# A change to a kernel

A Trainium2 kernel in raw Bass. Each change is traced through the code before it is run; then its result is given, and at the end why.

## The inputs

From the reference program:

~~~python
kernel_name = 'mk_gnn_preln_d2_gnn_r8_8ed162'
~~~

The reference program's inputs, by name, type and shape:

~~~text
x: float32 [12500, 32]
src: int32 [412500]
dst: int32 [412500]
edge_attr_4: float32 [412500, 4]
edge_attr_8: float32 [412500, 8]
L0_gnn_W: float32 [64, 32]
L0_gnn_b: float32 [32]
L1_gnn_W1: float32 [8, 64]
L1_gnn_b1: float32 [64]
L1_gnn_W2: float32 [64, 64]
L1_gnn_b2: float32 [64]
L1_gnn_W3: float32 [64, 256]
L1_gnn_b3: float32 [256]
L1_gnn_Ws: float32 [8, 8]
L1_gnn_Wv: float32 [8, 8]
~~~

## The kernel

This version passes the check below. Parts that the changes do not touch are left out, as marked.

~~~python
import concourse.bass as bass
from concourse import mybir
from contextlib import ExitStack
N = 12500
E = 412500
F = 32
MUL = 8
HR = 64
NB = 8
NTP = 4 * MUL * MUL
EPS = 1e-5
P = 128
C = 12
CHUNK = P * C
S = -(-E // CHUNK)
TWICE = S * CHUNK - E
MASKED = TWICE // C
assert TWICE % C == 0 and S % 2 == 1
PAIRS = C // 2
W = 56
NWIN = -(-N // W)
NPAD = N + W
GRP = 4
NG = C // GRP
B = MUL * MUL
TW = 7 * B
NP = 125
NJ = N // NP
QB = P // F
NQ = NJ // QB
QN = N // QB
JB = 15
JC = 4
def cut(n, wide):
    return [slice(a, min(n, a + wide)) for a in range(0, n, wide)]
def pieces(blocks, lasts):
    firsts = [0] + [last + 1 for last in lasts[:-1]]
    return [(last, slice(blocks[first].start, blocks[last].stop)) for first, last in zip(firsts, lasts)]
NORM_BLOCKS = [cut(NJ, NJ // 2), cut(NJ, JB)]
H_BLOCKS = [[-(-(q + 1) * NQ // (blocks[0].stop)) for q in range(QB)] for blocks in NORM_BLOCKS]
SUM_BLOCKS = cut(NQ, JC)
OUT_PIECES = pieces(SUM_BLOCKS, [3, 5, 6])
blocks_before = [0, len(NORM_BLOCKS[0]), len(NORM_BLOCKS[0]) + len(NORM_BLOCKS[1])]
K_ID, K_IOTA, K_COMB, K_THR = 0, P, P + W, P + W + 2 * F
K_ALL = K_THR + NWIN
def constants():
# ... lines 47 to 50 left out
    scale = 1.0 / np.sqrt(2.0 * MUL) / np.sqrt(16.0)
# ... lines 52 to 63 left out
def walk(eng, passes, step, at_start=None, at_end=None):
    even, odd = (S + 1) // 2, S // 2
    with eng.Fori(0, passes) as r:
        if at_start is not None:
            at_start(r)
        step(r=r, n=r * S, s=0, slot=0, use=r * even, then=r * odd)
        step(r=r, n=r * S + 1, s=1, slot=1, use=r * odd, then=r * even + 1)
        with eng.Fori(0, (S - 3) // 2) as i:
            step(r=r, n=r * S + i * 2 + 2, s=i * 2 + 2, slot=0, use=r * even + i + 1, then=r * odd + i + 1)
            step(r=r, n=r * S + i * 2 + 3, s=i * 2 + 3, slot=1, use=r * odd + i + 1, then=r * even + i + 2)
        step(r=r, n=r * S + (S - 1), s=S - 1, slot=0, use=r * even + (even - 1), then=None)
        if at_end is not None:
            at_end(r)
def is_early(s):
    return isinstance(s, int) and s < 2
def is_last(s):
    return isinstance(s, int) and s == S - 1
def edges_of(s, a):
    if isinstance(s, int):
        rows = a[min(s * CHUNK, E - CHUNK):min(s * CHUNK, E - CHUNK) + CHUNK]
    else:
        rows = a[bass.ds(s * CHUNK, CHUNK)]
    if len(rows.shape) == 1:
        return rows.rearrange("(p c) -> p c", c=C)
    return rows.rearrange("(p c) k -> p (c k)", c=C)
def gnn(nc, x, src, dst, ea4, ea8, w0, b0, w1, b1, w2, b2, w3, b3, ws, wv, consts, out):
    f32, i32 = mybir.dt.float32, mybir.dt.int32
    ALU, ACT, AX = mybir.AluOpType, mybir.ActivationFunctionType, mybir.AxisListType
    with ExitStack() as ctx:
        ctx.enter_context(nc.allow_non_contiguous_dma(reason="the small weights and tables, once"))
        def sb(name, shape, dt=f32):
            return ctx.enter_context(nc.sbuf_tensor(name, shape, dt))
        def sem(name):
            return ctx.enter_context(nc.semaphore(name))
# ... lines 98 to 100 left out
        stat = sb("stat", [P, 3, NJ])
        eps_sb = sb("eps_sb", [P, 1])
# ... lines 103 to 122 left out
        sh_sb = sb("sh_sb", [P, 2, C, 4])
# ... lines 124 to 126 left out
        rows = sb("rows", [P, 2, C, 2 * F])
# ... lines 128 to 131 left out
        coef = shared[:, 0:n_coef].rearrange("p (a c g u) -> p a c g u", a=2, c=C, g=3)
        coef_v = shared[:, n_coef:2 * n_coef].rearrange("p (a c i u) -> p a c i u", a=2, c=C, i=3)
        dots = shared[:, 2 * n_coef:].rearrange("p (c u i) -> p c u i", c=C, i=3)
# ... lines 135 to 145 left out
        w1_sb = sb("w1_sb", [C * NB, PAIRS, P])
# ... lines 147 to 154 left out
        ps = ctx.enter_context(nc.psum_tensor("ps", [P, 8, 512], f32))
        PS_IN, PS_H = 6, 7
        PS_SUM, PS_TURN, COMB = 6, 7, 2 * P
        h_dram = [nc.dram_tensor(f"h{k}_dram", [N, F], f32, kind="Internal").ap() for k in range(2)]
        act2_dram = nc.dram_tensor("act2_dram", [S, HR, PAIRS, 2, P], f32, kind="Internal").ap()
        low_dram = nc.dram_tensor("low_dram", [3 * P], f32, kind="Internal").ap()
        span_dram = nc.dram_tensor("span_dram", [3 * P], f32, kind="Internal").ap()
        quartered = sem("quartered")
        zeroed, consts_set, agg_zeroed = sem("zeroed"), sem("consts_set"), sem("agg_zeroed")
        x_in, k_in, weights_in, dst_in = sem("x_in"), sem("k_in"), sem("weights_in"), sem("dst_in")
        prep, ones = sem("prep"), sem("ones")
        spans, spans_out, spans_in = sem("spans"), sem("spans_out"), sem("spans_in")
        tables = sem("tables")
        centred, squared, spread, rooted, inverted = (sem(t) for t in ("centred", "squared", "spread", "rooted", "inverted"))
        h_ready, h_out = sem("h_ready"), sem("h_out")
        turned, hT_ready, self_ready, self_used = sem("turned"), sem("hT_ready"), sem("self_ready"), sem("self_used")
        summed, node_step, out_ready, out_sent = sem("summed"), sem("node_step"), sem("out_ready"), sem("out_sent")
        class Layer:
            def __init__(self, k):
                self.done = sem(f"done{k}")
                self.src_in = [sem(f"src_in{k}{a}") for a in range(2)]
                self.dst_in = [sem(f"dst_in{k}{a}") for a in range(2)]
                self.rad_in = [sem(f"rad_in{k}{a}") for a in range(2)]
                self.rows_in = [sem(f"rows_in{k}{a}") for a in range(2)]
                self.based = sem(f"based{k}")
                self.masked = sem(f"masked{k}")
                self.onehot = sem(f"onehot{k}")
                self.scattered = sem(f"scattered{k}")
                self.added = sem(f"added{k}")
                self.tick = sem(f"tick{k}")
                self.shifted = sem(f"shifted{k}")
        L0, L1 = Layer(0), Layer(1)
        turned_in, radT_done = sem("turned_in"), sem("radT_done")
        hid1, act1_done, hid2, act2_done = sem("hid1"), sem("act1_done"), sem("hid2"), sem("act2_done")
        scaled, dotted, coef_done = sem("scaled"), sem("dotted"), sem("coef_done")
        act2_out = [sem(f"act2_out{a}") for a in range(2)]
        act2_in = [sem(f"act2_in{a}") for a in range(2)]
        copied, sums_turned = sem("copied"), sem("sums_turned")
        turned_copied, combined = sem("turned_copied"), sem("combined")
        tpw, prod_a, prod_b, reduced, feats = sem("tpw"), sem("prod_a"), sem("prod_b"), sem("reduced"), sem("feats")
        block = ctx.enter_context(nc.Block())
        NW = QB * 5 + 2 + C + 2 * 3 + 2
        full = 2 * P
        def by_quarters(t):
            return t.rearrange("p (q j) f -> p q j f", q=QB)
        def by_node(t):
            return t.rearrange("(q p j) f -> p q j f", q=QB, j=NQ)
        def nodes_of(j):
            first = (j // NQ) * QN + j % NQ
            return slice(first, first + NQ * (NP - 1) + 1, NQ)
        def hidden_of(s):
            at = act2_dram[s:s + 1] if isinstance(s, int) else act2_dram[bass.ds(s, 1)]
            return at.rearrange("a h q b e -> h (a q) b e")
        @block.sync
        def _(sp):
            sp.dma_start(dst_two, dst[0:full * CHUNK].rearrange("(q p e) -> p q e", q=2, e=CHUNK)).then_inc(dst_in, 16)
            sp.dma_start(dst_rest[0:S - 1 - full], dst[full * CHUNK:(S - 1) * CHUNK].rearrange("(p e) -> p e", e=CHUNK)).then_inc(dst_in, 16)
            sp.dma_start(dst_rest[S - 1 - full:S - full], dst[E - CHUNK:E].rearrange("(p e) -> p e", e=CHUNK)).then_inc(dst_in, 16)
            sp.dma_start(by_quarters(x_sb[0:NP]), by_node(x)).then_inc(x_in, 16)
            sp.dma_start(k_sb[:], consts).then_inc(k_in, 16)
            sp.wait_ge(zeroed, 1)
            for q in range(QB):
                sp.dma_start(w_self0[q * F:q * F + F, q * F:q * F + F], w0[0:F]).then_inc(weights_in, 16)
                sp.dma_start(w_self1[q * F:q * F + MUL, q * F:q * F + MUL], ws).then_inc(weights_in, 16)
                for i in range(3):
                    at = q * F + MUL + i
                    sp.dma_start(w_self1[at:at + 3 * MUL - 2:3, at:at + 3 * MUL - 2:3], wv).then_inc(weights_in, 16)
            sp.dma_start(w_mean[64:64 + F, 0:F], w0[F:2 * F]).then_inc(weights_in, 16)
            sp.dma_start(bias0[:], b0.unsqueeze(0).broadcast_to([P, F])).then_inc(weights_in, 16)
            def write_h(k):
                for q in range(QB):
                    sp.wait_ge(h_ready, blocks_before[k] + H_BLOCKS[k][q])
                    sp.dma_start(by_node(h_dram[k])[:, q], by_quarters(h_sb[0:NP])[:, q]).then_inc(h_out, 16)
            sp.wait_ge(spans, 6)
            sp.dma_start(low_dram.rearrange("(q p) -> p q", q=3), low[:]).then_inc(spans_out, 16)
            sp.dma_start(span_dram.rearrange("(q p) -> p q", q=3), span[:]).then_inc(spans_out, 16)
            sp.wait_ge(spans_out, 32)
            sp.dma_start(base0[:], low_dram[0:S].unsqueeze(0).broadcast_to([P, S])).then_inc(spans_in, 16)
            sp.dma_start(span_row[:], span_dram.unsqueeze(0)).then_inc(spans_in, 16)
            write_h(0)
            sp.wait_ge(tables, 1)
            passes = sp.value_load(npass[0:1, 0:1], min_val=1, max_val=NWIN)
            def load0(r, n, s, slot, use, then):
                sp.wait_ge(L0.added, n + 1)
                sp.dma_start(src_sb[:, slot], edges_of(s, src)).then_inc(L0.src_in[slot], 16)
                sp.dma_start(dst_sb[:, slot], edges_of(s, dst)).then_inc(L0.dst_in[slot], 16)
                sp.dma_start(rad_sb[:, slot], edges_of(s, ea8)).then_inc(L0.rad_in[slot], 16)
            walk(sp, passes, load0)
            write_h(1)
            sp.wait_ge(act2_out[0], passes * (32 * ((S + 1) // 2)) + 32)
            sp.sem_inc(L1.tick)
            sp.wait_ge(act2_out[1], passes * (32 * (S // 2)) + 32)
            sp.sem_inc(L1.tick)
            def load1(r, n, s, slot, use, then):
                sp.wait_ge(scaled, n + 1)
                sp.dma_start(src_sb[:, slot], edges_of(s, src)).then_inc(L1.src_in[slot], 16)
                sp.wait_ge(tpw, n * NG + NG)
                sp.dma_start(act2_1[0:HR, slot], hidden_of(s).rearrange("h q b e -> h (q b e)")).then_inc(act2_in[slot], 16)
                sp.wait_ge(feats, n * NG + NG)
                sp.dma_start(dst_sb[:, slot], edges_of(s, dst)).then_inc(L1.dst_in[slot], 16)
                sp.dma_start(sh_sb[:, slot].rearrange("p c k -> p (c k)"), edges_of(s, ea4)).then_inc(L1.dst_in[slot], 16)
            walk(sp, passes, load1)
            for i, (last, js) in enumerate(OUT_PIECES):
                sp.wait_ge(out_ready, last + 1)
                sp.dma_start(by_node(out)[:, :, js], by_quarters(x_sb[0:NP])[:, :, js]).then_inc(out_sent, 16)
            sp.wait_ge(out_sent, 16 * len(OUT_PIECES))
        @block.gpsimd
        def _(pool):
            for t in (w_self0, w_self1, w_mean, w1_sb, w2_sb, w3_sb):
                nc.gpsimd.memset(t[:], 0.0)
            nc.gpsimd.memset(eps_sb[:], EPS)
            nc.gpsimd.memset(rows[:, :, :, F:2 * F], 0.0).then_inc(zeroed, 1)
            pool.wait_ge(zeroed, 1)
            nc.gpsimd.memset(w_mean[96:97, F:F + 1], 1.0).then_inc(zeroed, 1)
            pool.wait_ge(zeroed, 2)
            nc.gpsimd.memset(rows[:, :, :, F:F + 1], 1.0).then_inc(consts_set, 1)
            nc.gpsimd.memset(agg[:], 0.0).then_inc(agg_zeroed, 1)
            nc.gpsimd.memset(sums_sb[:], 0.0)
            for t in prod:
                nc.gpsimd.memset(t[:, :, 6 * MUL:B], 0.0).then_inc(consts_set, 1)
            pool.wait_ge(tables, 1)
            passes = pool.value_load(npass[0:1, 0:1], min_val=1, max_val=NWIN)
            for k, L in enumerate((L0, L1)):
                pool.wait_ge(h_out, 16 * QB * (k + 1))
                pool.sem_inc(L.tick)
                def gather(r, n, s, slot, use, then):
                    pool.wait_ge(L.src_in[slot], use * 16 + 16)
                    pool.sem_inc(L.tick)
                    if k == 0:
                        pool.wait_ge(L.scattered, n + 1)
                        pool.sem_inc(L.tick)
                    else:
                        pool.wait_ge(scaled, n + 1)
                        pool.sem_inc(L.tick)
                        pool.wait_ge(dotted, n + 1)
                        pool.sem_inc(L.tick)
                    for c in range(C):
                        pool.indirect_dma_start(
                            out=rows[:, slot, c, 0:F], out_offset=None, in_=h_dram[k],
                            in_offset=bass.IndirectOffsetOnAxis(ap=src_sb[:, slot, c:c + 1], axis=0),
                            bounds_check=N - 1, oob_is_err=False).then_inc(L.rows_in[slot], 16)
                walk(pool, passes, gather)
        @block.scalar
        def _(act):
            act.wait_ge(zeroed, 1)
            for c in range(C):
                act.dma_start(w1_sb[c * NB:c * NB + NB, c // 2, (c % 2) * HR:(c % 2) * HR + HR], w1).then_inc(weights_in, 16)
            for a in range(2):
                half = slice(a * HR, a * HR + HR)
                act.dma_start(w2_sb[half, half], w2).then_inc(weights_in, 16)
                act.dma_start(b1_sb[half], b1.unsqueeze(1)).then_inc(weights_in, 16)
                act.dma_start(b2_sb[half], b2.unsqueeze(1)).then_inc(weights_in, 16)
            act.dma_start(w3_raw[0:HR], w3).then_inc(weights_in, 16)
            act.dma_start(w3_raw[HR:HR + 1], b3.unsqueeze(0)).then_inc(weights_in, 16)
            def norm_help(k):
                for b, js in enumerate(NORM_BLOCKS[k]):
                    m = blocks_before[k] + b
                    act.wait_ge(centred, 2 * m + 2)
                    nc.scalar.activation(squares[0:NP, js], h_sb[0:NP, js], ACT.Square).then_inc(squared, 1)
                    act.wait_ge(spread, m + 1)
                    nc.scalar.activation(stat[0:NP, 2, js], stat[0:NP, 1, js], ACT.Sqrt, bias=eps_sb[0:NP, 0:1],
                                         scale=1.0 / F).then_inc(rooted, 1)
            def self_help(k):
                for q in range(NQ):
                    act.wait_ge(turned, k * NQ + q + 1)
                    if q + k * NQ >= 2:
                        act.wait_ge(self_ready, k * NQ + q - 1)
                    nc.scalar.activation(hT[:, q % 2], ps[:, q % 2, 0:NP], ACT.Copy).then_inc(hT_ready, 1)
            norm_help(0)
            self_help(0)
# ... lines 325 to 328 left out
            passes = act.value_load(npass[0:1, 0:1], min_val=1, max_val=NWIN)
            def mlp(r, n, s, slot, use, then):
                act.wait_ge(turned_in, n + 1)
                nc.scalar.activation(radT, ps[0:C * NB, PS_IN, 384:512], ACT.Copy).then_inc(radT_done, 1)
                for half in range(2):
                    act.wait_ge(hid1, n * 2 + (half + 1))
# ... lines 335 to 337 left out
                    if half == 0:
                        act.wait_ge(act2_out[slot], use * 32 + 32)
                    nc.scalar.activation(act2[:, slot, half * 3 * P:(half + 1) * 3 * P], ps[:, PS_H, 0:384],
                                         ACT.Silu, bias=b2_sb[:, 0:1]).then_inc(act2_done, 1)
                act.wait_ge(act2_done, n * 2 + 3)
                for b in range(2):
                    act.dma_start(hidden_of(s)[:, :, b], act2[b * HR:(b + 1) * HR, slot].rearrange("h (q e) -> h q e", e=P)
                                  ).then_inc(act2_out[slot], 16)
            act.sem_inc(scaled, 2)
            act.sem_inc(copied, 1)
            walk(act, passes, mlp)
            act.wait_ge(act2_out[0], passes * (32 * ((S + 1) // 2)) + 32)
            act.sem_inc(L1.tick)
            act.wait_ge(act2_out[1], passes * (32 * (S // 2)) + 32)
            act.sem_inc(L1.tick)
            zero, one = ident[HR:P, 0:1], ident[HR:HR + 1, HR:HR + 1]
            flat = hidden[:].rearrange("p a e -> p (a e)")
            nc.scalar.activation(flat[HR:P], zero.broadcast_to([P - HR, 2 * C * P]), ACT.Copy).then_inc(ones, 1)
            act.wait_ge(ones, 1)
            nc.scalar.activation(flat[HR:HR + 1], one.broadcast_to([1, 2 * C * P]), ACT.Copy).then_inc(ones, 1)
            norm_help(1)
            self_help(1)
            def copy_sums(n):
                act.wait_ge(L1.scattered, n * NG + 3 * NG)
                nc.scalar.activation(sums_sb[0:W], ps[0:W, PS_SUM, 0:4 * B], ACT.Copy).then_inc(copied, 1)
            def copy_turned(n):
                act.wait_ge(sums_turned, n + 1)
                act.wait_ge(combined, n + 1)
                nc.scalar.activation(turned_sb[:], ps[:, PS_TURN, 0:2 * P].rearrange("p (k e) -> p k e", k=2)[:, :, 0:W],
                                     ACT.Copy).then_inc(turned_copied, 1)
            def scale(r, n, s, slot, use, then):
                act.wait_ge(L1.rows_in[slot], use * (16 * C) + 16 * C)
                act.wait_ge(L1.dst_in[slot], use * 32 + 32)
                act.wait_ge(prod_b, n * NG + NG)
                nc.scalar.activation(coef[:, slot, :, 0], rows[:, slot, :, 0:MUL], ACT.Copy)
                for c in range(C):
                    nc.scalar.activation(coef[:, slot, c, 1], rows[:, slot, c, 0:MUL], ACT.Copy,
                                         scale=sh_sb[:, slot, c, 0:1])
                    last_scale = nc.scalar.activation(
                        coef_v[:, slot, c], rows[:, slot, c, MUL:F].rearrange("p (u i) -> p i u", i=3), ACT.Copy,
                        scale=sh_sb[:, slot, c, 0:1])
                    if c == 3 and not is_early(s):
                        copy_sums(n - 2)
                last_scale.then_inc(scaled, 1)
                if not is_early(s):
                    copy_turned(n - 2)
                if is_last(s):
                    copy_sums(n - 1)
                    copy_turned(n - 1)
                    copy_sums(n)
                    copy_turned(n)
            walk(act, passes, scale)
            act.wait_ge(L1.done, passes)
            nc.scalar.activation(quarters[(QB - 1) * F:], agg1[:, (QB - 1) * QN:N], ACT.Copy).then_inc(quartered, 1)
        @block.vector
        def _(dve):
            dve.sem_inc(L0.added, 2)
            dve.sem_inc(L1.added, 1)
            dve.sem_inc(feats, 2 * NG)
            dve.sem_inc(prod_b, 2 * NG)
            dve.sem_inc(dotted, 2)
            def centre(k, b):
                js, m = NORM_BLOCKS[k][b], blocks_before[k] + b
                xv, hv, total = x_sb[0:NP, js], h_sb[0:NP, js], stat[0:NP, 0, js]
                nc.vector.tensor_reduce(total, xv, AX.X, ALU.add).then_inc(centred, 1)
                dve.wait_ge(centred, 2 * m + 1)
                nc.vector.scalar_tensor_tensor(out=hv, in0=total.unsqueeze(2).broadcast_to([NP, js.stop - js.start, F]),
                                               scalar=-1.0 / F, in1=xv, op0=ALU.mult, op1=ALU.add).then_inc(centred, 1)
            def sum_squares(k, b):
                js, m = NORM_BLOCKS[k][b], blocks_before[k] + b
                dve.wait_ge(squared, m + 1)
                nc.vector.tensor_reduce(stat[0:NP, 1, js], squares[0:NP, js], AX.X, ALU.add).then_inc(spread, 1)
            def divide(k, b):
                js, m = NORM_BLOCKS[k][b], blocks_before[k] + b
                hv, inverse = h_sb[0:NP, js], stat[0:NP, 0, js]
                dve.wait_ge(rooted, m + 1)
                nc.vector.reciprocal(inverse, stat[0:NP, 2, js]).then_inc(inverted, 1)
                dve.wait_ge(inverted, m + 1)
                nc.vector.scalar_tensor_tensor(out=hv, in0=hv, scalar=0.0, in1=inverse.unsqueeze(2).broadcast_to([NP, js.stop - js.start, F]),
                                               op0=ALU.max, op1=ALU.mult).then_inc(h_ready, 1)
            def own_part(k):
                for q in range(NQ):
                    dve.wait_ge(self_ready, k * NQ + q + 1)
                    js = slice(q * QB, q * QB + QB)
                    got = ps[0:NP, 2 + q % 2, 0:P].rearrange("p (j f) -> p j f", f=F)
                    add = bias0[0:NP].unsqueeze(1).broadcast_to([NP, QB, F]) if k == 0 else x_sb[0:NP, js]
                    nc.vector.tensor_tensor(lin_sb[0:NP, js], got, add, ALU.add).then_inc(self_used, 1)
            def reach(chunks, columns, edges):
                nc.vector.tensor_reduce(low[chunks, columns], edges, AX.X, ALU.min).then_inc(spans, 1)
                nc.vector.tensor_reduce(span[chunks, columns], edges, AX.X, ALU.max).then_inc(spans, 1)
# ... lines 428 to 441 left out
            dve.wait_ge(spans_in, 32)
            nc.vector.tensor_reduce(widest[:, 0:1], span_row[:], AX.X, ALU.max).then_inc(prep, 1)
            dve.wait_ge(prep, 1)
            dve.wait_ge(k_in, 16)
            nc.vector.tensor_scalar(over[:], k_sb[0:1, K_THR:K_THR + NWIN], widest[:, 0:1], None, ALU.is_le).then_inc(prep, 1)
            dve.wait_ge(prep, 2)
            nc.vector.tensor_reduce(widest[:, 1:2], over[:], AX.X, ALU.add).then_inc(prep, 1)
            dve.wait_ge(prep, 3)
            nc.vector.tensor_scalar(npass[:], widest[:, 1:2], 1.0, None, ALU.add).then_inc(prep, 1)
            nc.vector.tensor_copy(base_at[:], base0[0:1]).then_inc(prep, 1)
            nc.vector.tensor_copy(base[:], base0[:]).then_inc(prep, 1)
            dve.wait_ge(prep, 6)
            dve.sem_inc(tables)
            dve.wait_ge(weights_in, 16 * NW)
            nc.vector.tensor_scalar(w_self1[:], w_self1[:], MUL ** -0.5, None, ALU.mult).then_inc(prep, 1)
            for g, own in enumerate((2, 0, 1, 3)):
                nc.vector.tensor_copy(w3_sb[0:HR + 1, g * B:(g + 1) * B].rearrange("p (w u) -> p w u", w=MUL),
                                      w3_raw[:, own * B:(own + 1) * B].rearrange("p (u w) -> p w u", w=MUL)).then_inc(prep, 1)
            dve.wait_ge(prep, 11)
            own_part(0)
            passes = dve.value_load(npass[0:1, 0:1], min_val=1, max_val=NWIN)
            iota = k_sb[:, K_IOTA:K_IOTA + W].unsqueeze(1).broadcast_to([P, C, W])
            def one_hot(L, r, n, s, slot, between=None):
                start = base[:, s:s + 1] if isinstance(s, int) else base[:, bass.ds(s, 1)]
                nc.vector.tensor_tensor(local[:], dst_sb[:, slot], start.broadcast_to([P, C]), ALU.subtract).then_inc(L.based, 1)
                if between is not None:
                    between()
                dve.wait_ge(L.based, n + 1)
                if is_last(s):
                    nc.vector.memset(local[0:MASKED], -1.0).then_inc(L.masked, 1)
                    dve.wait_ge(L.masked, r + 1)
                nc.vector.tensor_tensor(onehot[:, slot], iota, local[:].unsqueeze(2).broadcast_to([P, C, W]),
                                        ALU.is_equal).then_inc(L.onehot, 1)
            def window(s):
                at = base_at[0:1, s:s + 1] if isinstance(s, int) else base_at[0:1, bass.ds(s, 1)]
                return dve.value_load(at, min_val=0, max_val=N)
            def next_windows(L, each, credit):
                def at_end(r):
                    dve.wait_ge(L.added, (r + 1) * (S * each) + credit)
                    nc.vector.tensor_scalar(base[:], base[:], float(W), None, ALU.add).then_inc(L.shifted, 1)
                    dve.wait_ge(L.shifted, r * 2 + 1)
                    nc.vector.tensor_scalar(base_at[:], base[0:1], float(N), None, ALU.min).then_inc(L.shifted, 1)
                    dve.wait_ge(L.shifted, r * 2 + 2)
                    dve.sem_inc(L.done)
                return at_end
            dve.wait_ge(agg_zeroed, 1)
            def sum_rows(r, n, s, slot, use, then):
                dve.wait_ge(L0.dst_in[slot], use * 16 + 16)
                dve.wait_ge(L0.scattered, n + 1)
                one_hot(L0, r, n, s, slot)
                at = window(s)
                dve.wait_ge(L0.scattered, n + 3)
                dve.wait_ge(L0.added, n + 2)
                cols = agg0[:, bass.ds(at, W)]
                nc.vector.tensor_tensor(cols, cols, ps[64:128, slot, 0:W], ALU.add).then_inc(L0.added, 1)
            walk(dve, passes, sum_rows, at_end=next_windows(L0, 1, 2))
            def add_mean(b):
# ... lines 499 to 516 left out
                nc.vector.scalar_tensor_tensor(out=x_sb[0:NP, js], in0=h, scalar=0.0, in1=x_sb[0:NP, js],
                                               op0=ALU.max, op1=ALU.add).then_inc(node_step, 1)
                dve.wait_ge(node_step, 5 * b + 5)
            for b in range(len(NORM_BLOCKS[1])):
# ... lines 521 to 529 left out
            def weights_of(g):
                return ps[:, 2 * g:2 * g + 2].rearrange("p b (t k) -> p (b t) k", k=NTP)
            def add_window(n_added, at):
                dve.wait_ge(combined, n_added + 2)
                dve.wait_ge(L1.added, n_added + 1)
                cols = agg1[:, bass.ds(at, W)]
                nc.vector.tensor_tensor(cols, cols, ps[0:F, PS_TURN, COMB:COMB + W], ALU.add).then_inc(L1.added, 1)
            def products(r, n, s, slot, use, then):
                before2 = None if is_early(s) else window(s - 2)
                before, here = (window(s - 1), window(s)) if is_last(s) else (None, None)
                dve.wait_ge(L1.dst_in[slot], use * 32 + 32)
                dve.wait_ge(L1.scattered, n * NG + NG)
                def vectors_by_sh1():
                    dve.wait_ge(L1.rows_in[slot], use * (16 * C) + 16 * C)
                    nc.vector.tensor_tensor(
                        dots[:], rows[:, slot, :, MUL:F].rearrange("p c (u i) -> p c u i", i=3),
                        sh_sb[:, slot, :, 1:4].unsqueeze(2).broadcast_to([P, C, MUL, 3]), ALU.mult).then_inc(dotted, 1)
                one_hot(L1, r, n, s, slot, vectors_by_sh1)
                dve.wait_ge(dotted, n + 3)
                nc.vector.tensor_reduce(coef[:, slot, :, 2], dots[:], AX.X, ALU.add).then_inc(coef_done, 1)
                def times_scalars(g):
                    m, ts = n * NG + g, slice(g * GRP, g * GRP + GRP)
                    dve.wait_ge(tpw, m + 1 + 2 * NG)
                    if g == 0:
                        dve.wait_ge(coef_done, n + 1)
                        dve.wait_ge(scaled, n + 3)
                    nc.vector.tensor_tensor(
                        prod[slot][:, ts, 4 * B:7 * B].rearrange("p t (g w u) -> p t g w u", g=3, w=MUL),
                        weights_of(g)[:, :, 0:3 * B].rearrange("p t (g w u) -> p t g w u", g=3, w=MUL),
                        coef[:, slot, ts].unsqueeze(3).broadcast_to([P, GRP, 3, MUL, MUL]), ALU.mult).then_inc(prod_a, 1)
                def times_vectors(g):
                    ts = slice(g * GRP, g * GRP + GRP)
                    nc.vector.tensor_tensor(
                        prod[slot][:, ts, B:4 * B].rearrange("p t (i w u) -> p t i w u", i=3, w=MUL),
                        weights_of(g)[:, :, 3 * B:4 * B].rearrange("p t (w u) -> p t w u", w=MUL).unsqueeze(2).broadcast_to([P, GRP, 3, MUL, MUL]),
                        coef_v[:, slot, ts].unsqueeze(3).broadcast_to([P, GRP, 3, MUL, MUL]), ALU.mult).then_inc(prod_b, 1)
                def sum_over_u(g):
                    m, ts = n * NG + g, slice(g * GRP, g * GRP + GRP)
                    dve.wait_ge(prod_a, m + 1)
                    dve.wait_ge(prod_b, m + 1 + 2 * NG)
                    nc.vector.tensor_reduce(
                        prod[slot][:, ts, 0:3 * MUL], prod[slot][:, ts, 2 * B:5 * B].rearrange("p t (k u) -> p t k u", u=MUL),
                        AX.X, ALU.add).then_inc(reduced, 1)
                def times_sh1(g):
                    ts = slice(g * GRP, g * GRP + GRP)
                    dve.wait_ge(reduced, n * NG + g + 1)
                    nc.vector.tensor_tensor(
                        prod[slot][:, ts, 3 * MUL:6 * MUL].rearrange("p t (i w) -> p t i w", i=3),
                        prod[slot][:, ts, 2 * MUL:3 * MUL].unsqueeze(2).broadcast_to([P, GRP, 3, MUL]),
                        sh_sb[:, slot, ts, 1:4].unsqueeze(3).broadcast_to([P, GRP, 3, MUL]), ALU.mult).then_inc(feats, 1)
                times_scalars(0)
                times_vectors(0)
                if not is_early(s):
                    add_window(n - 2, before2)
                for g in range(1, NG):
                    times_scalars(g)
                    sum_over_u(g - 1)
                    times_vectors(g)
                    times_sh1(g - 1)
                sum_over_u(NG - 1)
                times_sh1(NG - 1)
                if is_last(s):
                    add_window(n - 1, before)
                    add_window(n, here)
            walk(dve, passes, products, at_end=next_windows(L1, 1, 1))
            dve.wait_ge(self_used, 2 * NQ)
            for q in range(QB - 1):
                nc.vector.tensor_copy(quarters[q * F:(q + 1) * F], agg1[:, q * QN:(q + 1) * QN]).then_inc(quartered, 1)
            for b, js in enumerate(SUM_BLOCKS):
                got = ps[0:NP, b, 0:(js.stop - js.start) * P].rearrange("p (j q f) -> p q j f", q=QB, f=F)
                dve.wait_ge(summed, -(-NJ // JB) + b + 1)
                nc.vector.tensor_tensor(by_quarters(x_sb[0:NP])[:, :, js], got, by_quarters(lin_sb[0:NP])[:, :, js],
                                        ALU.add).then_inc(out_ready, 1)
        @block.tensor
        def _(pe):
            pe.sem_inc(L0.scattered, 2)
            pe.sem_inc(L1.scattered, 2 * NG)
            pe.sem_inc(tpw, 2 * NG)
            pe.sem_inc(combined, 1)
            pe.wait_ge(k_in, 16)
            pe.wait_ge(weights_in, 16 * NW)
            pe.wait_ge(consts_set, 1)
            def own_part(k):
                wt = w_self0 if k == 0 else w_self1
                def product(q):
                    pe.wait_ge(hT_ready, k * NQ + q + 1)
                    if k * NQ + q >= 2:
                        pe.wait_ge(self_used, k * NQ + q - 1)
                    nc.tensor.matmul(ps[0:NP, 2 + q % 2, 0:P], hT[:, q % 2], wt[:], start=True, stop=True).then_inc(self_ready, 1)
                pe.wait_ge(h_ready, blocks_before[k + 1])
                for q in range(NQ):
                    if q >= 2:
                        pe.wait_ge(hT_ready, k * NQ + q - 1)
                    nc.tensor.transpose(ps[:, q % 2, 0:NP], h_sb[0:NP, q * QB:q * QB + QB].rearrange("p j f -> p (j f)"),
                                        k_sb[0:NP, K_ID:K_ID + NP]).then_inc(turned, 1)
                    if q >= 1:
                        product(q - 1)
                product(NQ - 1)
            own_part(0)
            pe.wait_ge(tables, 1)
            passes = pe.value_load(npass[0:1, 0:1], min_val=1, max_val=NWIN)
            pe.wait_ge(self_used, NQ)
            def turn_in(n, slot, use):
                pe.wait_ge(L0.rad_in[slot], use * 16 + 16)
                nc.tensor.transpose(ps[0:C * NB, PS_IN, 384:512], rad_sb[:, slot], ident).then_inc(turned_in, 1)
            def hidden1(n, half):
                if half == 0:
                    pe.wait_ge(radT_done, n + 1)
                else:
                    pe.wait_ge(act1_done, n * 2 + 1)
                for q in range(3):
                    ins = nc.tensor.matmul(ps[:, PS_IN, q * P:q * P + P], w1_sb[:, half * 3 + q], radT, start=True, stop=True)
                ins.then_inc(hid1, 1)
            def hidden2(n, half):
                pe.wait_ge(act1_done, n * 2 + half + 1)
                pe.wait_ge(act2_done, n * 2 + half + 1)
                nc.tensor.matmul(ps[:, PS_H, 0:3 * P], w2_sb[:], act1[:, half].rearrange("p q e -> p (q e)"),
                                 start=True, stop=True).then_inc(hid2, 1)
            def sum_rows(r, n, s, slot, use, then):
                turn_in(n, slot, use)
                for half in range(2):
                    hidden1(n, half)
                    hidden2(n, half)
                pe.wait_ge(L0.rows_in[slot], use * (16 * C) + 16 * C)
                pe.wait_ge(L0.onehot, n + 1)
                pe.wait_ge(L0.added, n + 1)
                for c in range(C):
                    ins = nc.tensor.matmul(ps[64:128, slot, 0:W], rows[:, slot, c], onehot[:, slot, c],
                                           start=(c == 0), stop=(c == C - 1))
                ins.then_inc(L0.scattered, 1)
            walk(pe, passes, sum_rows)
            pe.wait_ge(L0.done, passes)
            for b in range(-(-NJ // JB)):
                for j in range(b * JB, min(NJ, b * JB + JB)):
                    at = (j - b * JB) * (F + 1)
                    ins = nc.tensor.matmul(ps[0:NP, b, at:at + F + 1], agg0[:, nodes_of(j)],
                                           w_mean[64:128], start=True, stop=True)
                ins.then_inc(summed, 1)
            pe.wait_ge(prep, 11)
            own_part(1)
            pe.wait_ge(self_used, 2 * NQ)
            pe.wait_ge(ones, 2)
            pe.wait_ge(consts_set, 3)
            def weights(n, g, slot, use):
                if g == 0:
                    pe.wait_ge(act2_in[slot], use * 16 + 16)
                for t in range(GRP):
                    tile = (g * GRP + t) * P
                    ins = nc.tensor.matmul(ps[:, 2 * g + t // 2, (t % 2) * NTP:(t % 2 + 1) * NTP],
                                           act2_1[:, slot, tile:tile + P], w3_sb[:], start=True, stop=True)
                ins.then_inc(tpw, 1)
            def scatter(n, g, slot):
                if g == 0:
                    pe.wait_ge(L1.onehot, n + 1)
                    pe.wait_ge(copied, n + 1)
                pe.wait_ge(feats, n * NG + g + 1 + 2 * NG)
                for c in range(g * GRP, g * GRP + GRP):
                    first = prod[slot][:, c, 0:1]
                    features = bass.AP(first.tensor, first.offset, [list(first.ap[0]), [5 * B, 2], [1, 2 * B]])
                    ins = nc.tensor.matmul(ps[0:W, PS_SUM, 0:4 * B], onehot[:, slot, c], features,
                                           start=(c == 0), stop=(c == C - 1))
                ins.then_inc(L1.scattered, 1)
            def turn_sums(n):
                pe.wait_ge(copied, n + 2)
                pe.wait_ge(L1.added, n + 1)
                for k in range(2):
                    ins = nc.tensor.transpose(ps[:, PS_TURN, k * P:(k + 1) * P], sums_sb[:, k * P:(k + 1) * P], ident)
                ins.then_inc(sums_turned, 1)
            def combine(n):
                pe.wait_ge(turned_copied, n + 1)
                for k, own in enumerate((1, 0)):
                    ins = nc.tensor.matmul(ps[0:F, PS_TURN, COMB:COMB + W], k_sb[:, K_COMB + own * F:K_COMB + own * F + F],
                                           turned_sb[:, k], start=(k == 0), stop=(k == 1))
                ins.then_inc(combined, 1)
            def start(r):
                pe.wait_ge(prod_b, r * (S * NG) + 2 * NG)
                weights(r * S, 0, 0, r * ((S + 1) // 2))
                weights(r * S, 1, 0, None)
                weights(r * S, 2, 0, None)
# ... lines 709 to 734 left out
_INS = ['x', 'src', 'dst', 'edge_attr_4', 'edge_attr_8', 'L0_gnn_W', 'L0_gnn_b', 'L1_gnn_W1', 'L1_gnn_b1', 'L1_gnn_W2',
        'L1_gnn_b2', 'L1_gnn_W3', 'L1_gnn_b3', 'L1_gnn_Ws', 'L1_gnn_Wv']
def kernel(**inputs):
# ... lines 738 to 745 left out
    for name, a in arrays.items():
        args.append(nc.dram_tensor(name, a.shape, mybir.dt.from_np(a.dtype), kind="ExternalInput").ap())
    args.append(nc.dram_tensor("out_x", (N, F), mybir.dt.float32, kind="ExternalOutput").ap())
# ... lines 749 to 752 left out
~~~

## The check

Each version is built for the chip and then run in the instruction-level simulator with its race detector on. The run must end, and the outputs must be finite and agree with the reference within bounds. A version can fail by a data race, a semaphore race, a deadlock, NaN or inf, wrong values, a read of memory that it has not written, or a refusal by the build. The simulator fills memory that was never written with NaN and refuses most reads of bytes that still belong to an earlier tile. The race detector takes semaphore waits and drains, with what follows from them, as order. Queue order serves between TensorE's matmuls and transposes, except in the row-tile case below; on another engine it does not order a compute instruction's write after an earlier compute instruction's read, whatever the distance. It also counts as data races, when nothing orders them, two engines on one PSUM bank and 32-partition quadrant, reads included; two matmuls from different row tiles of one tiling mode into one bank and quadrant; and two Pool instructions in which different Q7 cores both read or both write the same 16 partitions, the cores being counted from each operand's start partition. A wait on an engine's compute instruction covers its earlier compute instructions. Most reads of SBUF or PSUM bytes last written under another tensor's name are refused, padding included.

## Change 1, to the kernel above

~~~diff
--- before.py
+++ after.py
@@ -36,8 +36,8 @@
 def pieces(blocks, lasts):
     firsts = [0] + [last + 1 for last in lasts[:-1]]
     return [(last, slice(blocks[first].start, blocks[last].stop)) for first, last in zip(firsts, lasts)]
-NORM_BLOCKS = [cut(NJ, NJ // 2), cut(NJ, JB)]
-H_BLOCKS = [[-(-(q + 1) * NQ // (blocks[0].stop)) for q in range(QB)] for blocks in NORM_BLOCKS]
+NORM_BLOCKS = [cut(NJ, NJ // 2), cut(5 * JB, JB) + [slice(5 * JB, 87), slice(87, 95), slice(95, NJ)]]
+H_BLOCKS = [[1 + sum(js.stop < (q + 1) * NQ for js in blocks) for q in range(QB)] for blocks in NORM_BLOCKS]
 SUM_BLOCKS = cut(NQ, JC)
 OUT_PIECES = pieces(SUM_BLOCKS, [3, 5, 6])
 blocks_before = [0, len(NORM_BLOCKS[0]), len(NORM_BLOCKS[0]) + len(NORM_BLOCKS[1])]
@@ -159,7 +159,7 @@
         act2_dram = nc.dram_tensor("act2_dram", [S, HR, PAIRS, 2, P], f32, kind="Internal").ap()
         low_dram = nc.dram_tensor("low_dram", [3 * P], f32, kind="Internal").ap()
         span_dram = nc.dram_tensor("span_dram", [3 * P], f32, kind="Internal").ap()
-        quartered = sem("quartered")
+        quartered, w1_in = sem("quartered"), sem("w1_in")
         zeroed, consts_set, agg_zeroed = sem("zeroed"), sem("consts_set"), sem("agg_zeroed")
         x_in, k_in, weights_in, dst_in = sem("x_in"), sem("k_in"), sem("weights_in"), sem("dst_in")
         prep, ones = sem("prep"), sem("ones")
@@ -175,7 +175,7 @@
                 self.src_in = [sem(f"src_in{k}{a}") for a in range(2)]
                 self.dst_in = [sem(f"dst_in{k}{a}") for a in range(2)]
                 self.rad_in = [sem(f"rad_in{k}{a}") for a in range(2)]
-                self.rows_in = [sem(f"rows_in{k}{a}") for a in range(2)]
+                self.rows_in = [[sem(f"rows_in{k}{a}{g}") for g in range(NG)] for a in range(2)]
                 self.based = sem(f"based{k}")
                 self.masked = sem(f"masked{k}")
                 self.onehot = sem(f"onehot{k}")
@@ -193,7 +193,7 @@
         turned_copied, combined = sem("turned_copied"), sem("combined")
         tpw, prod_a, prod_b, reduced, feats = sem("tpw"), sem("prod_a"), sem("prod_b"), sem("reduced"), sem("feats")
         block = ctx.enter_context(nc.Block())
-        NW = QB * 5 + 2 + C + 2 * 3 + 2
+        NW = QB * 5 + 2 + 2 * 3 + 2
         full = 2 * P
         def by_quarters(t):
             return t.rearrange("p (q j) f -> p q j f", q=QB)
@@ -246,7 +246,7 @@
             sp.wait_ge(act2_out[1], passes * (32 * (S // 2)) + 32)
             sp.sem_inc(L1.tick)
             def load1(r, n, s, slot, use, then):
-                sp.wait_ge(scaled, n + 1)
+                sp.wait_ge(scaled, n * NG + NG)
                 sp.dma_start(src_sb[:, slot], edges_of(s, src)).then_inc(L1.src_in[slot], 16)
                 sp.wait_ge(tpw, n * NG + NG)
                 sp.dma_start(act2_1[0:HR, slot], hidden_of(s).rearrange("h q b e -> h (q b e)")).then_inc(act2_in[slot], 16)
@@ -272,6 +272,8 @@
             nc.gpsimd.memset(sums_sb[:], 0.0)
             for t in prod:
                 nc.gpsimd.memset(t[:, :, 6 * MUL:B], 0.0).then_inc(consts_set, 1)
+            for c in range(C):
+                pool.dma_start(w1_sb[c * NB:c * NB + NB, c // 2, (c % 2) * HR:(c % 2) * HR + HR], w1).then_inc(w1_in, 16)
             pool.wait_ge(tables, 1)
             passes = pool.value_load(npass[0:1, 0:1], min_val=1, max_val=NWIN)
             for k, L in enumerate((L0, L1)):
@@ -284,21 +286,20 @@
                         pool.wait_ge(L.scattered, n + 1)
                         pool.sem_inc(L.tick)
                     else:
-                        pool.wait_ge(scaled, n + 1)
+                        pool.wait_ge(scaled, n * NG + NG)
                         pool.sem_inc(L.tick)
-                        pool.wait_ge(dotted, n + 1)
+                        pool.wait_ge(dotted, n * NG + NG)
                         pool.sem_inc(L.tick)
                     for c in range(C):
                         pool.indirect_dma_start(
                             out=rows[:, slot, c, 0:F], out_offset=None, in_=h_dram[k],
                             in_offset=bass.IndirectOffsetOnAxis(ap=src_sb[:, slot, c:c + 1], axis=0),
-                            bounds_check=N - 1, oob_is_err=False).then_inc(L.rows_in[slot], 16)
+                            bounds_check=N - 1, oob_is_err=False).then_inc(L.rows_in[slot][c // GRP], 16)
                 walk(pool, passes, gather)
         @block.scalar
         def _(act):
             act.wait_ge(zeroed, 1)
-            for c in range(C):
-                act.dma_start(w1_sb[c * NB:c * NB + NB, c // 2, (c % 2) * HR:(c % 2) * HR + HR], w1).then_inc(weights_in, 16)
+            nc.scalar.activation(stat[:, 2, 0:1], eps_sb[:], ACT.Sqrt)
             for a in range(2):
                 half = slice(a * HR, a * HR + HR)
                 act.dma_start(w2_sb[half, half], w2).then_inc(weights_in, 16)
@@ -343,7 +344,7 @@
                 for b in range(2):
                     act.dma_start(hidden_of(s)[:, :, b], act2[b * HR:(b + 1) * HR, slot].rearrange("h (q e) -> h q e", e=P)
                                   ).then_inc(act2_out[slot], 16)
-            act.sem_inc(scaled, 2)
+            act.sem_inc(scaled, 2 * NG)
             act.sem_inc(copied, 1)
             walk(act, passes, mlp)
             act.wait_ge(act2_out[0], passes * (32 * ((S + 1) // 2)) + 32)
@@ -366,21 +367,22 @@
                 nc.scalar.activation(turned_sb[:], ps[:, PS_TURN, 0:2 * P].rearrange("p (k e) -> p k e", k=2)[:, :, 0:W],
                                      ACT.Copy).then_inc(turned_copied, 1)
             def scale(r, n, s, slot, use, then):
-                act.wait_ge(L1.rows_in[slot], use * (16 * C) + 16 * C)
                 act.wait_ge(L1.dst_in[slot], use * 32 + 32)
                 act.wait_ge(prod_b, n * NG + NG)
-                nc.scalar.activation(coef[:, slot, :, 0], rows[:, slot, :, 0:MUL], ACT.Copy)
-                for c in range(C):
-                    nc.scalar.activation(coef[:, slot, c, 1], rows[:, slot, c, 0:MUL], ACT.Copy,
-                                         scale=sh_sb[:, slot, c, 0:1])
-                    last_scale = nc.scalar.activation(
-                        coef_v[:, slot, c], rows[:, slot, c, MUL:F].rearrange("p (u i) -> p i u", i=3), ACT.Copy,
-                        scale=sh_sb[:, slot, c, 0:1])
-                    if c == 3 and not is_early(s):
+                for g in range(NG):
+                    ts = slice(g * GRP, g * GRP + GRP)
+                    act.wait_ge(L1.rows_in[slot][g], use * (16 * GRP) + 16 * GRP)
+                    nc.scalar.activation(coef[:, slot, ts, 0], rows[:, slot, ts, 0:MUL], ACT.Copy)
+                    for c in range(ts.start, ts.stop):
+                        nc.scalar.activation(coef[:, slot, c, 1], rows[:, slot, c, 0:MUL], ACT.Copy,
+                                             scale=sh_sb[:, slot, c, 0:1])
+                        last_scale = nc.scalar.activation(
+                            coef_v[:, slot, c], rows[:, slot, c, MUL:F].rearrange("p (u i) -> p i u", i=3), ACT.Copy,
+                            scale=sh_sb[:, slot, c, 0:1])
+                    last_scale.then_inc(scaled, 1)
+                    if g == 0 and not is_early(s):
                         copy_sums(n - 2)
-                last_scale.then_inc(scaled, 1)
-                if not is_early(s):
-                    copy_turned(n - 2)
+                        copy_turned(n - 2)
                 if is_last(s):
                     copy_sums(n - 1)
                     copy_turned(n - 1)
@@ -395,7 +397,7 @@
             dve.sem_inc(L1.added, 1)
             dve.sem_inc(feats, 2 * NG)
             dve.sem_inc(prod_b, 2 * NG)
-            dve.sem_inc(dotted, 2)
+            dve.sem_inc(dotted, 2 * NG)
             def centre(k, b):
                 js, m = NORM_BLOCKS[k][b], blocks_before[k] + b
                 xv, hv, total = x_sb[0:NP, js], h_sb[0:NP, js], stat[0:NP, 0, js]
@@ -461,11 +463,9 @@
             own_part(0)
             passes = dve.value_load(npass[0:1, 0:1], min_val=1, max_val=NWIN)
             iota = k_sb[:, K_IOTA:K_IOTA + W].unsqueeze(1).broadcast_to([P, C, W])
-            def one_hot(L, r, n, s, slot, between=None):
+            def one_hot(L, r, n, s, slot):
                 start = base[:, s:s + 1] if isinstance(s, int) else base[:, bass.ds(s, 1)]
                 nc.vector.tensor_tensor(local[:], dst_sb[:, slot], start.broadcast_to([P, C]), ALU.subtract).then_inc(L.based, 1)
-                if between is not None:
-                    between()
                 dve.wait_ge(L.based, n + 1)
                 if is_last(s):
                     nc.vector.memset(local[0:MASKED], -1.0).then_inc(L.masked, 1)
@@ -536,23 +536,24 @@
                 nc.vector.tensor_tensor(cols, cols, ps[0:F, PS_TURN, COMB:COMB + W], ALU.add).then_inc(L1.added, 1)
             def products(r, n, s, slot, use, then):
                 before2 = None if is_early(s) else window(s - 2)
-                before, here = (window(s - 1), window(s)) if is_last(s) else (None, None)
                 dve.wait_ge(L1.dst_in[slot], use * 32 + 32)
                 dve.wait_ge(L1.scattered, n * NG + NG)
-                def vectors_by_sh1():
-                    dve.wait_ge(L1.rows_in[slot], use * (16 * C) + 16 * C)
+                one_hot(L1, r, n, s, slot)
+                def vectors_by_sh1(g):
+                    ts = slice(g * GRP, g * GRP + GRP)
+                    dve.wait_ge(L1.rows_in[slot][g], use * (16 * GRP) + 16 * GRP)
                     nc.vector.tensor_tensor(
-                        dots[:], rows[:, slot, :, MUL:F].rearrange("p c (u i) -> p c u i", i=3),
-                        sh_sb[:, slot, :, 1:4].unsqueeze(2).broadcast_to([P, C, MUL, 3]), ALU.mult).then_inc(dotted, 1)
-                one_hot(L1, r, n, s, slot, vectors_by_sh1)
-                dve.wait_ge(dotted, n + 3)
-                nc.vector.tensor_reduce(coef[:, slot, :, 2], dots[:], AX.X, ALU.add).then_inc(coef_done, 1)
+                        dots[:, ts], rows[:, slot, ts, MUL:F].rearrange("p c (u i) -> p c u i", i=3),
+                        sh_sb[:, slot, ts, 1:4].unsqueeze(2).broadcast_to([P, GRP, MUL, 3]), ALU.mult).then_inc(dotted, 1)
+                def sum_over_i(g):
+                    ts = slice(g * GRP, g * GRP + GRP)
+                    dve.wait_ge(dotted, n * NG + g + 1 + 2 * NG)
+                    nc.vector.tensor_reduce(coef[:, slot, ts, 2], dots[:, ts], AX.X, ALU.add).then_inc(coef_done, 1)
                 def times_scalars(g):
                     m, ts = n * NG + g, slice(g * GRP, g * GRP + GRP)
                     dve.wait_ge(tpw, m + 1 + 2 * NG)
-                    if g == 0:
-                        dve.wait_ge(coef_done, n + 1)
-                        dve.wait_ge(scaled, n + 3)
+                    dve.wait_ge(coef_done, m + 1)
+                    dve.wait_ge(scaled, m + 1 + 2 * NG)
                     nc.vector.tensor_tensor(
                         prod[slot][:, ts, 4 * B:7 * B].rearrange("p t (g w u) -> p t g w u", g=3, w=MUL),
                         weights_of(g)[:, :, 0:3 * B].rearrange("p t (g w u) -> p t g w u", g=3, w=MUL),
@@ -577,16 +578,22 @@
                         prod[slot][:, ts, 3 * MUL:6 * MUL].rearrange("p t (i w) -> p t i w", i=3),
                         prod[slot][:, ts, 2 * MUL:3 * MUL].unsqueeze(2).broadcast_to([P, GRP, 3, MUL]),
                         sh_sb[:, slot, ts, 1:4].unsqueeze(3).broadcast_to([P, GRP, 3, MUL]), ALU.mult).then_inc(feats, 1)
+                vectors_by_sh1(0)
+                sum_over_i(0)
                 times_scalars(0)
                 times_vectors(0)
-                if not is_early(s):
-                    add_window(n - 2, before2)
                 for g in range(1, NG):
+                    vectors_by_sh1(g)
+                    sum_over_u(g - 1)
+                    sum_over_i(g)
+                    times_sh1(g - 1)
                     times_scalars(g)
-                    sum_over_u(g - 1)
                     times_vectors(g)
-                    times_sh1(g - 1)
+                    if g == 1 and not is_early(s):
+                        add_window(n - 2, before2)
                 sum_over_u(NG - 1)
+                if is_last(s):
+                    before, here = window(s - 1), window(s)
                 times_sh1(NG - 1)
                 if is_last(s):
                     add_window(n - 1, before)
@@ -597,7 +604,7 @@
                 nc.vector.tensor_copy(quarters[q * F:(q + 1) * F], agg1[:, q * QN:(q + 1) * QN]).then_inc(quartered, 1)
             for b, js in enumerate(SUM_BLOCKS):
                 got = ps[0:NP, b, 0:(js.stop - js.start) * P].rearrange("p (j q f) -> p q j f", q=QB, f=F)
-                dve.wait_ge(summed, -(-NJ // JB) + b + 1)
+                dve.wait_ge(summed, len(NORM_BLOCKS[1]) + b + 1)
                 nc.vector.tensor_tensor(by_quarters(x_sb[0:NP])[:, :, js], got, by_quarters(lin_sb[0:NP])[:, :, js],
                                         ALU.add).then_inc(out_ready, 1)
         @block.tensor
@@ -608,6 +615,7 @@
             pe.sem_inc(combined, 1)
             pe.wait_ge(k_in, 16)
             pe.wait_ge(weights_in, 16 * NW)
+            pe.wait_ge(w1_in, 16 * C)
             pe.wait_ge(consts_set, 1)
             def own_part(k):
                 wt = w_self0 if k == 0 else w_self1
@@ -650,18 +658,19 @@
                 for half in range(2):
                     hidden1(n, half)
                     hidden2(n, half)
-                pe.wait_ge(L0.rows_in[slot], use * (16 * C) + 16 * C)
                 pe.wait_ge(L0.onehot, n + 1)
                 pe.wait_ge(L0.added, n + 1)
                 for c in range(C):
+                    if c % GRP == 0:
+                        pe.wait_ge(L0.rows_in[slot][c // GRP], use * (16 * GRP) + 16 * GRP)
                     ins = nc.tensor.matmul(ps[64:128, slot, 0:W], rows[:, slot, c], onehot[:, slot, c],
                                            start=(c == 0), stop=(c == C - 1))
                 ins.then_inc(L0.scattered, 1)
             walk(pe, passes, sum_rows)
             pe.wait_ge(L0.done, passes)
-            for b in range(-(-NJ // JB)):
-                for j in range(b * JB, min(NJ, b * JB + JB)):
-                    at = (j - b * JB) * (F + 1)
+            for b, js in enumerate(NORM_BLOCKS[1]):
+                for j in range(js.start, js.stop):
+                    at = (j - js.start) * (F + 1)
                     ins = nc.tensor.matmul(ps[0:NP, b, at:at + F + 1], agg0[:, nodes_of(j)],
                                            w_mean[64:128], start=True, stop=True)
                 ins.then_inc(summed, 1)
~~~

### Trace

1. Hunks, in the diff's order.
- `NORM_BLOCKS[1]`, `H_BLOCKS`: the second norm goes from 7 blocks to 8. `blocks_before`, `h_ready`, `summed` and a PSUM bank index follow.
- `w1_in` is a new semaphore, and `rows_in` becomes NG=3 semaphores per slot.
- `NW` loses C. The twelve `w1_sb` DMAs move from ACT to Pool.
- `load1` and Pool `gather`: thresholds on `scaled` and `dotted` are scaled by NG.
- ACT gains `activation(stat[:, 2, 0:1], eps_sb[:], ACT.Sqrt)`.
- `scale` works per group, and `copy_turned(n - 2)` moves up after group 0.
- DVE: `dots` and `coef[..., 2]` are made per group, `add_window(n - 2, ...)` moves to g == 1, and the `before, here` loads move later.
- The final `summed` threshold changes. PE waits `w1_in`, waits `rows_in` per group, and the mean loop runs over `NORM_BLOCKS[1]`.

2. Block arithmetic. NJ=100, NQ=25, JB=15. `cut(75, 15)` gives stops 15, 30, 45, 60, 75, and the three slices add 87, 95, 100, so there are 8 blocks covering 0..100. `H_BLOCKS[1]` gives 2, 4, 5, 8: quarter 0 ends at 25, inside block 15..30 (the second); 50 lies in block 45..60 (the fourth); 75 ends the fifth; 100 ends the eighth. `H_BLOCKS[0]` stays 1, 1, 2, 2. `blocks_before` = [0, 2, 10], and `own_part(1)` waits `h_ready` >= 10, which matches 2+8. The counts agree.

3. Final sums. The mean loop makes 8 `summed` increments, and DVE waits `len(NORM_BLOCKS[1]) + b + 1`, that is 9 upward. The lines that add the rest are left out. The constant moved by one with the number of blocks, so this is consistent.

4. The mean loop's PSUM. `nc.tensor.matmul(ps[0:NP, b, at:at + F + 1], ...)` with `b` from `enumerate(NORM_BLOCKS[1])`. The widest block has 15 nodes, 15*33 = 495 columns of 512, so a bank holds it. Before, b ran 0..6; now it reaches 7, and bank 7 is `PS_H`. Who used bank 7 last, and is that use finished?
- In L0, `hidden2` writes `ps[:, PS_H, 0:3 * P]` and increments `hid2`.
- ACT's `mlp` reads `ps[:, PS_H, 0:384]` with Silu and increments `act2_done`.
- PE before `hidden2(n, half)` waits `act2_done` >= 2n+half+1. ACT waits `act2_done` >= 2n+3 after both halves, that is after 2n+2 of its own increments, so one credit was given in an unprinted line. Hence `hidden2(n, 1)` waits for the Silu of (n, 0) only.
- For the last chunk n = L, the Silu of (L, 1) follows `hid2` of (L, 1). After issuing that matmul PE waits `L0.onehot`, `L0.added`, `L0.rows_in[slot][g]`, then `L0.done`, and no further `act2_done`.

5. Could one of those waits carry the last Silu along?
- `L0.onehot` and `L0.added` come from DVE, whose `sum_rows` waits `L0.dst_in`, `L0.scattered`, `L0.based`, `L0.masked` and `L0.added`. None is incremented by ACT.
- `L0.rows_in` comes from Pool's gathers, which wait `L0.src_in` and `L0.scattered`.
- SP's `load0` waits `L0.added` only.
- `L0.done` is incremented by DVE after `L0.added` and `L0.shifted`.
So no path from `act2_done` of (L, 1) reaches PE before the mean loop. The waits on `act2_out`, which do follow the Silu, are in SP, in ACT and perhaps later code. The PE loop is printed whole and has no wait inside. `prep` and `own_part(1)` come after it.

6. Was this safe before with bank 6? Bank 6 is `PS_IN`, read by ACT for `radT` and for the first hidden layer. `hidden2(L, 1)` waits `act1_done` >= 2L+2, which is the last read of that bank, so b = 6 was ordered. Bank 7 was not touched by the old loop. The new b = 7 matmuls, for j = 95..99, write partitions 0..124 of bank 7, all four quadrants that the Silu reads. The columns also overlap: 0..164 against 0..383. The Trainium skill states that a TensorE write and a ScalarE access to one bank and quadrant must be kept apart by semaphores, and that the hardware does not arbitrate. Twelve row-sum matmuls and ninety-five mean matmuls stand in between, but elapsed time is not an order. This is a race on the printed lines.

7. ACT's warm-up Sqrt. It reads `eps_sb` after `zeroed` >= 1; that increment sits on a later Pool memset, so it covers the `eps_sb` one. It writes `stat[:, 2, 0:1]`, which `rooted` activations later write. Are the two writes ordered? ACT's Square increments `squared`, DVE waits it before `spread`, and ACT waits `spread` before the real Sqrt. The Square's increment covers the earlier Sqrt, so the chain closes it.

8. `w1_sb`. Pool waited `zeroed` >= 2 before these DMAs, after its memsets of `w1_sb`. PE waits `w1_in` >= 192 = 16*12. `NW` = 20+2+6+2 = 30; printed increments: SP 4*5+2 = 22, ACT 3*2+2 = 8. This matches.

9. Gather groups. Each `rows_in[slot][g]` gets 4*16 = 64 per use, and the waits are `use * 64 + 64`. Pool in L1 waits `scaled` and `dotted` >= 3n+3 with a credit of 6: chunk 0 passes at once, and chunk 2 waits 9, all three groups of chunk 0. The slot is free by then.

10. Per-group DVE work. `dotted` wait 3n+g+1+6 and `coef_done` wait m+1 are exact. `dots[:, ts]` is rewritten for n+1 after `times_scalars(g)` of n waited `coef_done`, which orders the earlier read. The read of `coef` by `times_scalars` is closed through `prod_a`, waited in `sum_over_u`, before ACT or DVE reuses the slot. `sum_over_i(g)` and `scaled` both precede `times_scalars(g)`. These hold.

11. Does `copy_turned(n - 2)` after group 0 hang ACT? It waits `sums_turned` >= n-1. PE's order of `turn_sums` is in the left-out group_steps. In the old code DVE's `add_window(n - 2)` came before any `feats` of chunk n, so `combined` for n-2 needed at most `prod_b` of (n, 0); that needs only `scaled` of group 0, which ACT has already given. No cycle follows from the printed lines. The later `add_window` at g == 1 itself increments only `L1.added`, though its waits also hold the DVE work behind it.

12. Weighing. Step 5 is the only fault found: PE's b = 7 write to bank 7 is unordered with ACT's last L0 Silu read of that bank. It holds on every schedule as a missing order, and needs no particular timing for a detector working from semaphores. The remaining places close, with `copy_turned` resting partly on unseen PE lines. The forecast is a data race in PSUM, met at the end of layer 0.

Verdict before the run: it fails with a data race (chance of passing: 10 in 100).

### Result

The version failed with a data race.

~~~text
PsumBankConflict: PSUM bank conflict (core 0): PE WRITE(ps) and the earlier Activation READ(ps) both use PSUM bank 7, partitions 0-31, and nothing orders them: the earlier instruction is Activation instruction #1919 and engine PE is only synchronized with Activation instructions through #1918.
Prior Instruction I-1206 : ACT Activation wait:S[hid2]>=R[Activation_tmp_1201] out=[dt.float32@hidden_set+384:[[3072, 128], [1, 384]]] in=[dt.float32@ps_set+3584:[[4096, 128], [1, 384]], dt.float32@b2_sb_set:[[1, 128], [1, 1]], 1, 0] func=ActivationFunctionType.Silu  update:S[act2_done]++1
Current Instruction I-3270 :  PE Matmult out=[dt.float32@ps_set+3584:[[4096, 125], [1, 33]]] in=[dt.float32@w_mean_set+2112:[[33, 64], [1, 33]], dt.float32@agg_set+812979:[[12556, 64], [25, 125]]] start_tensor_calc=True stop_tensor_calc=True tile_size=(64, 128) tile_position=(64, 0) 
~~~

## Trying a fix

Steps 4 to 6 found this. ACT #1919 is the layer-0 Silu that reads bank 7 and adds to `act2_done`; PE I-3270, the mean matmul at `b` = 7, writes there, knowing ACT only through #1918. The loop needs a wait for the last `act2_done`, one credit plus 2S per pass.

~~~diff
--- before.py
+++ after.py
@@ -669,4 +669,5 @@
             walk(pe, passes, sum_rows)
             pe.wait_ge(L0.done, passes)
+            pe.wait_ge(act2_done, passes * (2 * S) + 1)
             for b, js in enumerate(NORM_BLOCKS[1]):
                 for j in range(js.start, js.stop):
~~~

Each pass makes 2S Silu increments. The printed waits need one credit: `hidden2` of chunk 0 waits for 1, and ACT waits for 2n+3 after 2n+2 of its own. The threshold is therefore the final count, which orders the last Silu before bank 7 is written. That Silu depends only on matmuls and stores already issued, so no cycle is likely. The unseen `add_mean` and group steps could still hide a fault of layer 1. Chance of passing: 85 in 100.

The patched version passed the check.

The pass confirms that the wait orders the last Silu before bank 7 is written and that no second fault followed in the check; the patched version was not run on a chip. It cures the fault. Standing before the loop, it also orders the blocks of banks 0 to 6 after that Silu, which the fault does not ask for; by the printed lines a wait only at `b == PS_H` would do, but that form was not run. The credit is inferred from printed waits; its line is left out.

## Why change 1 failed

The rule comes from the check: two engines on one PSUM bank and quadrant need an order. Before the change the loop ended at bank 6, so no mean matmul touched `PS_H`.

The Trainium skill's PSUM page calls the hazard real, with an error and bad data when accesses overlap. Whether they overlap on a chip is not run: 12 row-sum matmuls and 95 mean matmuls are issued in between.

The trace in hindsight. The forecast was right, and by the real cause: steps 4 and 5 found bank 7, the Silu of the last half and the missing `act2_done` wait. Step 6's contrast with bank 6 holds on the printed waits; the first-layer Silu lines that signal `act1_done` are left out.

Step 10 reaches the right end, but gives the wrong wait for ACT: ACT's reuse of `coef` is ordered by its own wait on `prod_b`, whose increment comes after `times_scalars` of the same group on DVE, not by the `prod_a` wait in `sum_over_u`.

Step 11 has one false phrase, "that needs only `scaled` of group 0": `times_scalars(0)` also waits `tpw` and `coef_done`, neither given by ACT there. That step also rested on the left-out group_steps and could not be closed on the page. The patched version keeps the same ACT and DVE order, so its pass settles that doubt for the simulator. The per-group gathers, the moved `w1_sb` DMAs and the ACT warm-up Sqrt passed with it, though no run tested any of them alone.

To carry over. When a change adds iterations to a loop whose index is a PSUM bank, list the last user of each newly reached bank and find the wait that covers its final access; a wait lagging by one step does not by itself cover that final access.
